# A change to a kernel

A Trainium2 kernel in raw Bass. Each change is traced through the code before it is run; then its result is given, and at the end why.

## The inputs

From the reference program:

~~~python
kernel_name = 'mk_gnn_ffn_d4_gnn_r32_9fc779'
~~~

The reference program's inputs, by name, type and shape:

~~~text
x: float32 [3125, 256]
src: int32 [50000]
dst: int32 [50000]
L0_gnn_W: float32 [4, 64, 256]
L0_gnn_attn: float32 [4, 128]
L0_ffn_gate_w: float32 [256, 8]
L0_ffn_gate_b: float32 [8]
L0_ffn_w1: float32 [8, 256, 1024]
L0_ffn_b1: float32 [8, 1024]
L0_ffn_w2: float32 [8, 1024, 256]
L0_ffn_b2: float32 [8, 256]
L1_gnn_W1: float32 [256, 256]
L1_gnn_b1: float32 [256]
L1_gnn_W2: float32 [256, 256]
L1_gnn_b2: float32 [256]
L1_gnn_wa1: float32 [256]
L1_gnn_ba1: float32 [1]
L1_gnn_wa2: float32 [256]
L1_gnn_ba2: float32 [1]
L1_ffn_Wg: float32 [8, 256]
L1_ffn_bg: float32 [8]
L1_ffn_W1: float32 [8, 1024, 256]
L1_ffn_b1: float32 [8, 1024]
L1_ffn_W2: float32 [8, 256, 1024]
L1_ffn_b2: float32 [8, 256]
L2_gnn_W: float32 [256, 256]
L2_gnn_b: float32 [256]
L2_ffn_gamma: float32 [256]
L2_ffn_beta: float32 [256]
L2_ffn_Wr: float32 [256, 8]
L2_ffn_br: float32 [8]
L2_ffn_W1: float32 [8, 256, 512]
L2_ffn_b1: float32 [8, 512]
L2_ffn_W2: float32 [8, 512, 256]
L2_ffn_b2: float32 [8, 256]
L3_gnn_w1: float32 [256, 256]
L3_gnn_b1: float32 [256]
L3_gnn_gamma: float32 [256]
L3_gnn_beta: float32 [256]
L3_gnn_w2: float32 [256, 256]
L3_gnn_b2: float32 [256]
L3_gnn_w_gcn: float32 [256, 256]
L3_gnn_b_gcn: float32 [256]
L3_ffn_Wg: float32 [256, 8]
L3_ffn_bg: float32 [8]
L3_ffn_W1: float32 [8, 256, 512]
L3_ffn_b1: float32 [8, 512]
L3_ffn_W2: float32 [8, 512, 256]
L3_ffn_b2: float32 [8, 256]
~~~

## The kernel

This version passes the check below. Parts that the changes do not touch are left out, as marked.

~~~python
from contextlib import ExitStack
import concourse.bass as bass
import concourse.mybir as mybir
ALU = mybir.AluOpType
ACT = mybir.ActivationFunctionType
AX = mybir.AxisListType.X
F32 = mybir.dt.float32
I32 = mybir.dt.int32
N = 3125
P = 128
T = -(-N // P)
NP = T * P
LAST = N - (T - 1) * P
U = 5
G = T // U
D = 256
H = D // 128
EDGES = 50000
HEADS = 4
HD = D // HEADS
EXPERTS = 8
SLOTS = 128
ROWS_X = NP + SLOTS
EXACT = 4095.0
FAR = 1e30
BIG = 3.0e38
EPS = 1e-5
B4 = 4
GATE_BIAS = {0: "L0_ffn_gate_b", 1: "L1_ffn_bg", 2: "L2_ffn_br", 3: "L3_ffn_bg"}
# ... lines 30 to 35 stand in the diff
    def __enter__(self):
        return self
    def sb(self, name, shape, dt=F32):
        return self.ctx.enter_context(self.nc.sbuf_tensor(f"{self.name}_{name}", shape, dt))
    def ps(self, name, shape=(128, 512)):
        return self.ctx.enter_context(self.nc.psum_tensor(f"{self.name}_{name}", list(shape), F32))
    def sem(self, name):
        s = self.nc.alloc_semaphore(f"{self.name}_{name}")
        self.sems.append(s)
        return s
# ... lines 46 to 50 left out
def turns(eng, body, last=G):
    body(0)
    with eng.Fori(1, last - 1) as g:
        body(g)
    body(last - 1)
def ago(g, k, n):
    return (g, k - n) if k >= n else (g - 1, k - n + U)
def bcast(row, parts):
    return bass.AP(tensor=row.tensor, offset=row.offset, ap=[[0, parts]] + [list(x) for x in row.ap])
class Kernel:
    def __init__(self, nc, inp, out):
        self.nc, self.inp, self.out = nc, inp, out
        self.ctx = ExitStack()
        def dram(name, shape):
            return nc.dram_tensor(name, shape, F32, kind="Internal").ap()
        self.adj = dram("adj", [NP, NP])
        self.adjT = dram("adjT", [NP, NP])
        self.xres = dram("xres", [3 * ROWS_X, D])
# ... lines 69 to 74 stand in the diff
            return self.ctx.enter_context(nc.sbuf_tensor(name, shape, dt))
        self.ident = sb("ident", [128, 128])
        self.norm = sb("norm", [P, T])
        self.norm_self = sb("norm_self", [P, T])
        self.upto = sb("upto", [P, P])
# ... lines 80 to 86 left out
        self.exact = sb("exact", [1, 1], I32)
        self.a_src = sb("a_src", [P, HEADS, T])
# ... lines 89 to 92 left out
        self.gidx = sb("gidx", [SLOTS, nb], I32)
        self.sidx = sb("sidx", [SLOTS, nb], I32)
        self.wslot = sb("wslot", [SLOTS, nb])
        self.eblk = sb("eblk", [1, nb // B4], I32)
def tiles_of(x):
    return x.rearrange("(t p) d -> p t d", p=P)
def constants(K):
    nc = K.nc
    with Phase(nc, "const") as ph:
        dumped = ph.sb("dumped", [SLOTS, 2, D])
        made, written = ph.sem("made"), ph.sem("written")
        with nc.Block() as block:
            @block.sync
            def _(e):
                e.dma_start(K.xres[0:N, :].rearrange("n d -> (n d)").rearrange("(a b) -> a b", a=P), K.inp["x"].rearrange("n d -> (n d)").rearrange("(a b) -> a b", a=P)).then_inc(written, 16)
                e.wait_ge(made, 1)
                e.dma_start(K.xres[N:NP, :], dumped[0:NP - N, 0, :]).then_inc(written, 16)
                e.dma_start(K.xres[NP:NP + SLOTS, :], dumped[:, 1, :]).then_inc(written, 16)
                e.wait_ge(written, 48)
            @block.gpsimd
            def _(e):
                approx = dict(allow_small_or_imprecise_dtypes=True)
# ... lines 115 to 120 left out
                e.affine_select(out=K.real[:], in_=K.real[:], compare_op=ALU.is_ge, fill=0.0, base=N - 1,
                                pattern=[[-P, T], [0, EXPERTS]], channel_multiplier=-1)
                e.affine_select(out=K.ident[:], in_=K.ident[:], compare_op=ALU.not_equal, fill=1.0, base=0,
                                pattern=[[-1, 128]], channel_multiplier=1)
                e.affine_select(out=K.upto[:], in_=K.upto[:], compare_op=ALU.is_ge, fill=0.0, base=0,
                                pattern=[[1, P]], channel_multiplier=-1)
# ... lines 127 to 133 left out
        self.eng, self.sem, self.n = eng, sem, 0
# ... lines 135 to 137 left out
    def settle(self):
        self.eng.wait_ge(self.sem, self.n)
def node_stats(e, link, x, st, mean, rstd, sq, diff, power, x_in=None, each=16):
# ... lines 141 to 154 left out
    link(e.scalar_tensor_tensor(out=rstd[:], in0=sq[:], scalar=0.25, in1=rstd[:], op0=ALU.mult, op1=ALU.add))
    link.settle()
    inverse_root(e, link, rstd, sq, diff, power)
def inverse_root(e, link, x, root, tmp, power):
    asked, given, n = power
    e.sem_inc(asked, 1)
# ... lines 161 to 175 left out
def load_x(e, K, x, x_in):
    for g in range(G):
        e.dma_start(x[:, g * U:(g + 1) * U, :], tiles_of(K.xres[0:NP, :])[:, g * U:(g + 1) * U, :]).then_inc(x_in[g], 16)
def project(K, layer, w, M, bias, finish_steps):
    nc = K.nc
    with Phase(nc, f"proj{layer}") as ph:
        F = finish_steps(K, ph)
# ... lines 183 to 197 left out
        xn_made, turned, xT_made, y_sum, y_made, step = (ph.sem(n) for n in ("xn_made", "turned", "xT_made", "y_sum", "y_made", "step"))
        finished, row_turned, row_made, stored, tile_done = (ph.sem(n) for n in ("finished", "row_turned", "row_made", "stored", "tile_done"))
        base = {}
        power = (ph.sem("var_ready"), ph.sem("rstd_ready"), 1)
        with nc.Block() as block:
            @block.sync
            def _(e):
# ... lines 205 to 207 left out
                if bias is not None:
                    e.dma_start(bsb[:], bcast(bias, P)).then_inc(w_in, 16)
# ... lines 210 to 234 left out
            def _(e):
                e.wait_ge(w_in, base["w"])
                def product(g, k):
                    t, s = g * U + k, SLOT[k]
                    e.wait_ge(xT_made, t + 1)
                    if not (isinstance(t, int) and t < 3):
                        e.wait_ge(y_made, t - BACK[k] + 1)
# ... lines 242 to 244 left out
                def body(g):
                    for k in range(U):
                        t, s = g * U + k, SLOT[k]
                        e.wait_ge(xn_made, t + 1)
                        if not (isinstance(t, int) and t < 3):
                            e.wait_ge(xT_made, t - BACK[k] + 1)
                        for h in range(H):
                            ins = e.transpose(xT_ps[s][:, h * P:(h + 1) * P], xn[:, k, h * 128:(h + 1) * 128], K.ident[0:P, 0:P])
                        ins.then_inc(turned, 1)
                        if not (isinstance(t, int) and t < 1):
                            product(*ago(g, k, 1))
# ... lines 256 to 262 left out
            def _(e):
                root_of(e, power, sq, rstd)
                def body(g):
                    for k in range(U):
                        t = g * U + k
                        s = SLOT[k]
                        e.wait_ge(turned, t + 1)
                        if not (isinstance(t, int) and t < 3):
                            e.wait_ge(y_sum, t - BACK[k] + 1)
                        e.copy(xT[:, s, :, :].rearrange("p h n -> p (h n)"), xT_ps[s][:, 0:H * P]).then_inc(xT_made, 1)
                turns(e, body)
            @block.vector
            def _(e):
                link = Chain(e, step)
                node_stats(e, link, x, st, mean, rstd, sq, diff, power, x_in)
                e.wait_ge(w_in, base["w"])
                def normalise(g, k):
                    t = g * U + k
                    if not (isinstance(t, int) and t < U):
                        e.wait_ge(turned, t - U + 1)
                        if added is not None:
                            e.wait_ge(added, t - U + 1)
                    e.tensor_scalar(xn[:, k, :], x[:, bass.ds(t, 1), :].rearrange("p a d -> p (a d)"), mean[:, bass.ds(t, 1)], rstd[:, bass.ds(t, 1)],
                                    ALU.subtract, ALU.mult).then_inc(xn_made, 1)
                def collect(g, k):
# ... lines 288 to 292 left out
                    if bias is None:
                        e.tensor_copy(o, y_ps[SLOT[k]][0:P, 0:M]).then_inc(y_made, 1)
                    else:
                        e.tensor_tensor(o, y_ps[SLOT[k]][0:P, 0:M], bsb[:], ALU.add).then_inc(y_made, 1)
# ... lines 297 to 304 left out
                def body(g):
                    for k in range(U):
                        normalise(g, k)
                        if not (isinstance(g, int) and g * U + k < 2):
                            collect(*ago(g, k, 2))
# ... lines 310 to 320 left out
                e.sem_inc(finished, 1)
# ... lines 322 to 350 left out
EP = 125
# ... lines 352 to 354 left out
DW = 32
WPT = P // DW
# ... lines 357 to 360 left out
def edge_ranges(K):
    nc = K.nc
    FP16 = mybir.dt.float16
    with Phase(nc, "rng") as ph:
# ... lines 365 to 387 left out
        loaded, made, valued, turned, step, ended, turned2, edged, turned3 = (
            ph.sem(n) for n in ("loaded", "made", "valued", "turned", "step", "ended", "turned2", "edged", "turned3"))
        with nc.Block() as block:
# ... lines 391 to 398 left out
            def _(e):
                approx = dict(allow_small_or_imprecise_dtypes=True)
                e.iota(number[:, 0, :], pattern=[[1, UROW]], base=1, channel_multiplier=UROW, **approx).then_inc(made, 1)
                e.iota(number[:, 1, :], pattern=[[-1, UROW]], base=ETILES, channel_multiplier=-UROW, **approx).then_inc(made, 1)
                e.iota(win_low[:], pattern=[[DW, NWIN]], base=0, channel_multiplier=0, **approx).then_inc(made, 1)
            @block.tensor
            def _(e):
                e.wait_ge(valued, 2)
                for i in range(2):
                    for b in range(4):
                        ins = e.transpose(tp[i][0:EP, b * ROWS:(b + 1) * ROWS], val[:, i, b * EP:(b + 1) * EP], K.ident[0:ROWS, 0:ROWS])
                    ins.then_inc(turned, 1)
# ... lines 411 to 420 left out
            def _(e):
# ... lines 422 to 433 left out
                e.tensor_scalar(val16[:], val[:, 1, :], -float(SHIFT), None, ALU.add).then_inc(rowed, 1)
# ... lines 435 to 441 left out
                e.sem_inc(windowed, 1)
# ... lines 443 to 452 left out
                e.sem_inc(ended, 1)
# ... lines 454 to 457 left out
                e.wait_ge(turned, 2)
# ... lines 459 to 496 left out
                e.sem_inc(edged, 1)
                e.wait_ge(turned3, 2)
                end, start, many, run, neg = (flat[:, i, :] for i in range(5))
                do(e.tensor_scalar(end, fl[0:1, 0:NWIN], 1.0, None, ALU.max))
                do(e.tensor_scalar(start, fl[0:1, NWIN:2 * NWIN], -1.0, float(ETILES), ALU.mult, ALU.add))
                do(e.tensor_scalar(neg, end, -1.0, None, ALU.add))
                do(e.tensor_tensor(start, start, neg, ALU.min))
                do(e.tensor_tensor(many, end, start, ALU.subtract))
                do(e.tensor_scalar(turns_n[:], many, float(QT - 1), None, ALU.add))
                do(e.tensor_scalar(turns_n[:], turns_n[:], QT.bit_length() - 1, None, ALU.arith_shift_right))
                do(e.tensor_copy(many, turns_n[:]))
                do(e.tensor_tensor_scan(run, one[:], many, 0.0, ALU.mult, ALU.add))
                do(e.tensor_tensor(run, run, many, ALU.subtract))
                do(e.scalar_tensor_tensor(out=end, in0=many, scalar=512.0, in1=start, op0=ALU.mult, op1=ALU.add))
                do(e.tensor_copy(K.range_i[:, 0, :], end))
                do(e.tensor_copy(K.range_i[:, 1, :], run))
def count_edges(K):
    nc = K.nc
    NB = 7
    BF16, FP16 = mybir.dt.bfloat16, mybir.dt.float16
    RING = 2
    widths = [min(4, T - 4 * b) for b in range(NB)]
    with Phase(nc, "cnt") as ph:
        lanes = ph.sb("lanes", [EP, P], FP16)
        cells = ph.sb("cells", [EP, 2 * HALF], FP16)
        offset = ph.sb("offset", [EP, NWIN])
        zero = ph.sb("zero", [EP, HALF], BF16)
        hot_src = ph.sb("hot_src", [EP, RING, QT, P], BF16)
        hot_cell = ph.sb("hot_cell", [EP, RING, QT, 2 * HALF], BF16)
# ... lines 526 to 538 stand in the diff
        root, tmp = ph.sb("root", [P, T]), ph.sb("tmp", [P, T])
# ... lines 540 to 547 stand in the diff
        laid = [ph.sem(f"laid{k}") for k in range(U)]
        adj3 = K.adj.rearrange("(t p) d -> p t d", p=P)
        BACKG = [1, 4, 4, 3, 3, 3, 3]
        def late(v, n):
            return not isinstance(v, int) or v >= n
        def back_by(g, k, n):
            return (g, k - n) if k >= n else (g - 1, k - n + U)
        def ranges_of(e, j, i):
            both = e.value_load(K.range_i[0:1, 0, bass.ds(WPT * j + i, 1)], min_val=0, max_val=512 * ETILES + ETILES - 1)
            return both & 511, both >> 9
        def earlier_of(e, j):
            return e.value_load(K.range_i[0:1, 1, bass.ds(WPT * j, 1)], min_val=0, max_val=ETILES * NWIN)
        def units_of(e, of_window, earlier, body):
            start, many = of_window
            with e.Fori(0, many) as q:
                body((start + q * QT).with_bounds(min_val=0, max_val=ETILES - 1), earlier + q)
        with nc.Block() as block:
            @block.gpsimd
            def _(e):
                approx = dict(allow_small_or_imprecise_dtypes=True)
                e.memset(blank[:], 0.0).then_inc(blank_made, 1)
# ... lines 569 to 574 stand in the diff
                    e.dma_start(a_row[:, h, :], bcast(K.rows_a[h], P)).then_inc(a_in, 16)
                e.wait_ge(blank_made, 1)
                for i in (1, 2):
                    e.dma_start(tiles_of(K.xres[i * ROWS_X:i * ROWS_X + NP, :]), blank[:].broadcast_to([P, T, D])).then_inc(blanked, 16)
                def keep_counts(g, k):
                    j = g * U + k
                    e.wait_ge(copied, NB * (j + 1))
                    e.sem_inc(seen, 1)
                    e.dma_start(K.adjT[bass.ds(j * P, P), :], cnt_sb[:, SLOT[k], :]).then_inc(kept[k], 16)
                def body(g):
                    for k in range(U):
                        j = g * U + k
                        e.wait_ge(stripped, 2 * WPT * (j + 1))
                        e.sem_inc(seen, 1)
                        e.dma_start(adj3[:, :, bass.ds(j * P, P)], strip[:, SLOT[k], :, :]).then_inc(laid[k], 16)
                        if late(j, 1):
                            keep_counts(*ago(g, k, 1))
                turns(e, body)
                keep_counts(G - 1, U - 1)
                for k in range(U):
                    e.wait_ge(kept[k], 16 * G)
                    e.wait_ge(laid[k], 16 * G)
                e.wait_ge(blanked, 32)
# ... lines 598 to 604 stand in the diff
                    if b == 0:
                        e.wait_ge(stripped, 2 * WPT * (j + 1))
                    if late(n, 3):
                        e.wait_ge(copied, n - BACKG[b] + 1)
                    for i in range(widths[b]):
                        ins = e.transpose(back[b % 3][0:P, i * P:(i + 1) * P], strip[:, SLOT[k], 4 * b + i, :], K.ident[:])
                    ins.then_inc(turned, 1)
                def body(g):
                    for k in range(U):
                        j = g * U + k
                        earlier = earlier_of(e, j)
                        for i in range(WPT):
                            w = WPT * j + i
                            of = ranges_of(e, j, i)
                            if late(w, 2):
                                e.wait_ge(stripped, 2 * (w - 1))
                            for h in range(2):
                                e.matmul(acc[i % 2][h][:, 0:HALF], zero[:, 0:P], zero[:, 0:HALF], start=True, stop=True)
                            def unit(t, p):
                                e.wait_ge(hot, p + 1)
                                at = bass.ds(p % RING, 1)
                                for n in range(QT):
                                    for h in range(2):
                                        ins = e.matmul(acc[i % 2][h][:, 0:HALF], hot_src[:, at, n, :].rearrange("p a d -> p (a d)"),
                                                       hot_cell[:, at, n, h * HALF:(h + 1) * HALF].rearrange("p a d -> p (a d)"), start=False, stop=False, skip_group_check=True)
                                ins.then_inc(used, 1)
# ... lines 631 to 636 stand in the diff
                                        turn_back(*ago(g, k, 1), b)
# ... lines 638 to 654 stand in the diff
                    if late(j, 3):
                        e.wait_ge(laid[kb], 16 * gb + 16)
                        e.wait_ge(turned, NB * (j - BACK[k] + 1))
                def copy_back(g, k, b):
                    j = g * U + k
# ... lines 660 to 666 stand in the diff
                def body(g):
                    for k in range(U):
                        j = g * U + k
                        strip_free(g, k)
                        for i in range(WPT):
                            e.wait_ge(counted, WPT * j + i + 1)
                            for h in range(2):
                                c0 = i * DW + h * DW // 2
                                e.copy(strip[:, SLOT[k], :, c0:c0 + DW // 2], acc[i % 2][h][:, 0:HALF].rearrange("p (t d) -> p t d", t=T)).then_inc(stripped, 1)
                            if late(j, 1):
# ... lines 677 to 719 stand in the diff
                            def unit(t, p):
                                e.wait_ge(used, p + 1)
                                into = bass.ds(p % RING, 1)
                                e.tensor_tensor(hot_src[:, into, :, :].rearrange("p a n d -> p (a n) d"), lanes[:].rearrange("p (a d) -> p a d", a=1).broadcast_to([EP, QT, P]),
                                                K.lane_of[:, bass.ds(t, QT)].rearrange("p (n a) -> p n a", a=1).broadcast_to([EP, QT, P]), ALU.is_equal)
                                for n in range(QT):
                                    ins = e.tensor_scalar(hot_cell[:, into, n, :].rearrange("p a d -> p (a d)"), cells[:], offset[:, bass.ds(w, 1)], K.key[:, bass.ds(t + n, 1)], ALU.add, ALU.is_equal)
# ... lines 727 to 737 stand in the diff
                link(e.tensor_tensor(t1[:], top[:], K.b_dst[:], ALU.add))
                link(e.tensor_scalar(t2[:], top[:], -0.5 * FAR, None, ALU.is_gt))
                link.settle()
                link(e.scalar_tensor_tensor(out=m[:], in0=t1[:], scalar=0.01, in1=t1[:], op0=ALU.mult, op1=ALU.max))
# ... lines 742 to 744 left out
                link(e.tensor_tensor(bm[:, 0, :, :], K.b_dst[:], m[:], ALU.subtract))
                link(e.scalar_tensor_tensor(out=bm[:, 1, :, :], in0=K.b_dst[:], scalar=0.01, in1=m[:], op0=ALU.mult, op1=ALU.subtract))
                link.settle()
                e.sem_inc(ready, 1)
# ... lines 749 to 754 left out
                link(e.tensor_reduce(top_all[:], acc[0][0][0:1, 0:P], AX, ALU.max))
                link.settle()
                link(e.tensor_scalar(K.exact[:], top_all[:], EXACT, None, ALU.is_le))
                link.settle()
def aggregate(K, layer, passes, matrix, M, feat_cols, weigh=None, scale=None):
    nc = K.nc
    F32R = mybir.dt.float32r
    E = EXPERTS
# ... lines 763 to 765 left out
    with Phase(nc, f"agg{layer}") as ph:
# ... lines 767 to 786 left out
        ps = [ph.ps(f"p{i}") for i in range(8)]
# ... lines 788 to 792 left out
        used, copied, tiled, x_made, rows_used = (ph.sem(n) for n in ("used", "copied", "tiled", "x_made", "rows_used"))
        exp_made, w_made, step = (ph.sem(n) for n in ("exp_made", "w_made", "step"))
        asked, given, xn_made, turned, xT_made, scored = (ph.sem(n) for n in ("asked", "given", "xn_made", "turned", "xT_made", "scored"))
# ... lines 796 to 799 left out
        for first, count, _ in WIDE:
# ... lines 801 to 811 left out
        with nc.Block() as block:
            @block.sync
            def _(e):
# ... lines 815 to 818 left out
                def store_x(q):
                    e.wait_ge(x_made, geometry(q)[0] + geometry(q)[1])
                    e.dma_start(rows_of(tiles_of(K.xres[0:NP, :]), q), rows_of(x, q)).then_inc(stored, 16)
# ... lines 822 to 825 left out
                for q in range(2):
                    first, count, chunks = geometry(q)
                    fc = feat_cols(passes[q])
                    def body(g):
                        for k in range(U):
                            t = g * U + k
                            i = q * T + t
                            if not (isinstance(i, int) and i < U):
                                e.wait_ge(used, i - U + 1)
                            e.dma_start(block_sb[:, k, 0:sum(chunks)], matrix[bass.ds(t * P, P), first * P:first * P + sum(chunks)]).then_inc(block_in[k], 16)
                            e.dma_start(feat[:, k, :], K.feat[bass.ds(t * P, P), fc:fc + 2 * M]).then_inc(block_in[k], 16)
                    body(0)
                    if q == 0:
                        for i in range(2):
                            e.dma_start(rows_of(x, i), rows_of(tiles_of(K.xres[0:NP, :]), i)).then_inc(x_in[i], 16)
# ... lines 841 to 856 left out
            def _(e):
                if not weigh:
                    exact = e.value_load(K.exact[0:1, 0:1], min_val=0, max_val=1)
                for q in range(2):
# ... lines 861 to 863 left out
                    def split_body(g):
                        for k in range(U):
# ... lines 866 to 878 left out
                            ins.then_inc(used, 1)
                    def body(g):
                        for k in range(U):
# ... lines 882 to 897 left out
                            ins.then_inc(used, 1)
# ... lines 899 to 905 left out
                    e.wait_ge(copied, 8 * (q + 1))
# ... lines 907 to 919 left out
                for p, of in enumerate(PAIRS):
# ... lines 921 to 926 left out
                    ins.then_inc(turned, 1)
# ... lines 928 to 931 left out
            def _(e):
                def evacuate(q):
                    e.wait_ge(used, T * (q + 1))
# ... lines 935 to 937 left out
                    for c, w in enumerate(geometry(q)[2]):
                        e.copy(sums[:, 0, c0:c0 + w], ps[c][0:M, 0:w]).then_inc(copied, 1)
# ... lines 940 to 944 left out
                def pair(p):
                    e.wait_ge(turned, p + 1)
# ... lines 947 to 950 left out
                for q in range(2):
# ... lines 952 to 955 left out
                    def body(g):
                        for k in range(U):
                            i = q * T + g * U + k
                            s = SLOT[k]
                            if not (isinstance(i, int) and i < 3):
                                e.wait_ge(used, i - BACK[k] + 1)
                            if weigh:
                                e.activation(wgt[:, s, 0:n], rows[:, q, 0:n], ACT.Sigmoid, bias=K.a2[:, bass.ds(g * U + k, 1)]).then_inc(exp_made, 1)
                            else:
                                e.wait_ge(block_in[k], 32 * (q * G + g) + 32)
                                e.copy(counts[:, s, 0:n], block_sb[:, k, 0:n]).then_inc(counts_made, 1)
                            if q == 1 and isinstance(g, int):
                                if (g, k) == (0, 0):
                                    evacuate(0)
                                if (g, k) == (G - 1, 0):
                                    root(0, 0)
                                if pre and (g, k) == (G - 1, 2):
                                    root(0, 1)
# ... lines 974 to 985 left out
            def _(e):
                link = Chain(e, step)
                def evacuate(q):
                    first, count, chunks = geometry(q)
                    e.wait_ge(used, T * (q + 1))
# ... lines 991 to 993 left out
                    for c, w in enumerate(chunks):
                        e.tensor_copy(sums[:, 1, c0:c0 + w], ps[4 + c][0:M, 0:w]).then_inc(copied, 1)
# ... lines 996 to 1078 left out
                    def body(g):
                        for k in range(U):
                            i, s = q * T + g * U + k, SLOT[k]
                            e.wait_ge(block_in[k], 32 * (q * G + g) + 32)
                            if weigh:
                                e.wait_ge(exp_made, i + 1)
                                e.tensor_tensor(wgt[:, s, 0:n], wgt[:, s, 0:n], block_sb[:, k, 0:n], ALU.mult).then_inc(w_made, 1)
                            else:
                                if not (isinstance(i, int) and i < 3):
                                    e.wait_ge(used, i - BACK[k] + 1)
                                e.tensor_scalar(top12[:, s, :].bitcast(I32), feat[:, k, :].bitcast(I32), -4096, None, ALU.bitwise_and).then_inc(split, 1)
                                e.wait_ge(split, 3 * i + 1)
                                e.tensor_copy(upper[:, s, :], top12[:, s, :]).then_inc(split, 1)
                                e.tensor_tensor(lower[:, s, :], feat[:, k, :], top12[:, s, :], ALU.subtract).then_inc(split, 1)
                            if q == 1 and isinstance(g, int):
                                between(g, k)
# ... lines 1095 to 1108 left out
CH = 4
# ... lines 1110 to 1115 left out
def edge_attention(K):
    nc = K.nc
    BF16, FP16 = mybir.dt.bfloat16, mybir.dt.float16
    V = 2 * HEADS
    DN = DENSE * P
    HF = HD + 1
    with Phase(nc, "att") as ph:
# ... lines 1123 to 1128 left out
        table = ph.sb("table", [P, T, V, 3], BF16)
# ... lines 1130 to 1135 left out
        hot = ph.sb("hot", [EP, 4, CH, P])
# ... lines 1137 to 1151 left out
        numbered, tabled, zeroed, x_in, stored, tick, passed = (ph.sem(n) for n in ("numbered", "tabled", "zeroed", "x_in", "stored", "tick", "passed"))
# ... lines 1153 to 1165 left out
        asked, given, xn_made, turned, xT_made, scored_x, gate_in = (ph.sem(n) for n in ("asked", "given", "xn_made", "turned", "xT_made", "scored_x", "gate_in"))
        xT_ps, lg_ps = lk
        def late(v, n=1):
            return not isinstance(v, int) or v >= n
# ... lines 1170 to 1187 left out
        def some(r):
# ... lines 1189 to 1199 left out
        with nc.Block() as block:
# ... lines 1201 to 1212 left out
                def body(r, dense, final):
                    if final:
                        return
                    for k in range(4):
                        c = 4 * r + k
                        e.wait_ge(gathered[k], 16 * CH * (r + 1))
                        e.sem_inc(tick, 1)
                        load_index(r + 1, k)
                        e.wait_ge(summed, c + 1)
                        e.sem_inc(tick, 1)
                        load_rows(r + 1, k)
# ... lines 1224 to 1235 left out
            def _(e):
                approx = dict(allow_small_or_imprecise_dtypes=True)
# ... lines 1238 to 1241 left out
                def body(r, dense, final):
                    for k in range(4):
                        c = 4 * r + k
                        e.wait_ge(index_in[k], 16 * (r + 1))
                        if late(c, 4):
                            e.wait_ge(msg_made, c)
                        e.sem_inc(tick, 1)
                        for i in range(CH):
                            e.indirect_dma_start(got[:, k, i, :], None, K.feat, bass.IndirectOffsetOnAxis(ap=index[:, k, i:i + 1], axis=0)).then_inc(gathered[k], 16)
# ... lines 1251 to 1303 left out
                def body(r, dense, final):
                    word = window_words(e, r, first_g)
                    for k in range(4):
                        c = 4 * r + k
                        if not (final and k >= 2):
                            look_up(c + 2, k + 2, word(k + 2))
                        gather_sums(c, k, word(k))
                        if dense == "both" and k == 1:
                            dense_sums(0 if isinstance(r, int) and r == 1 else 2 * r - 2, 1, r)
                        if dense == "both" and k == 3:
                            dense_sums(2 * r - 1, 0, r)
# ... lines 1315 to 1535 left out
        K.dst_col = ph.sb("dst_col", [EP, ETILES])
        K.src_lo, K.key = ph.sb("src_lo", [EP, ETILES]), ph.sb("key", [EP, ETILES + QT - 1])
        K.lane_of = ph.sb("lane_of", [EP, ETILES + QT - 1], mybir.dt.float16)
        K.src_i = ph.sb("src_i", [EP, ETILES], I32)
        K.range_i = ph.sb("range_i", [1, 2, NWIN], I32)
        K.win_i = ph.sb("win_i", [1, NCH], I32)
        K.first_g = ph.sb("first_g", [1, 2], I32)
        K.bm = ph.sb("bm", [P, 2, HEADS, T])
# ... lines 1544 to 1547 left out
def project_gate(K):
    def steps(K, ph):
        tmp = ph.sb("tmp", [P, U, 2, D])
        sums = ph.sb("sums", [P, 2, U])
        leaky, dotted, passed = ph.sem("leaky"), ph.sem("dotted"), ph.sem("passed")
# ... lines 1553 to 1582 left out
def project_mlp(K):
    nc = K.nc
    NC = len(CHUNKS)
    with Phase(nc, "mlp3") as ph:
# ... lines 1587 to 1606 left out
        xn_made, turned, xT_made, summed, h1_made, affine, relu_made, h2_made, y_made, finished = (
# ... lines 1608 to 1740 left out
def route(K, layer, choices, w_load):
# ... lines 1742 to 1744 left out
    NB = 32 if choices == 1 else 56
    E = EXPERTS
    first = layer == 0
    lg = K.lg
    with Phase(nc, f"route{layer}") as ph:
        eq, cand = (ph.sb(n, [P, T, E]) for n in ("eq", "cand"))
        oh = ph.sb("oh", [P, choices, T, E])
        top = ph.sb("top", [P, choices, T])
# ... lines 1753 to 1756 left out
        cnt, end, off = (ph.sb(n, [P, E]) for n in ("cnt", "end", "off"))
# ... lines 1758 to 1767 left out
        in_tile, tile_sum, table = (ph.ps(n) for n in ("in_tile", "tile_sum", "table"))
        step, exp_asked, exp_made, oh_made, ranked, hot_made, tabled = (
            ph.sem(n) for n in ("step", "exp_asked", "exp_made", "oh_made", "ranked", "hot_made", "tabled"))
        with nc.Block() as block:
# ... lines 1772 to 1796 left out
            def _(e):
# ... lines 1798 to 1892 left out
                tok, w_, used = (table[:, i * NB:(i + 1) * NB] for i in range(3))
# ... lines 1894 to 1896 left out
                if layer >= 2:
                    odd = free[:].rearrange("p (b i) -> p b i", i=2)[:, :, 1]
                    do(e.tensor_scalar(odd, odd, float((layer - 1) * ROWS_X), None, ALU.add))
                do(e.tensor_tensor(K.sidx[:, 0:NB], free[:], tok, ALU.add))
def experts(K, layer, choices, F, func):
    nc = K.nc
    NB = 32 if choices == 1 else 56
    FB = F // 512
    FC = F // 128
    E = EXPERTS
    TN = NB // B4
    first = layer == 0
    inp = K.inp
    with Phase(nc, f"ffn{layer}") as outer:
# ... lines 1911 to 1919 left out
        with Phase(nc, f"blk{layer}") as ph:
# ... lines 1921 to 1933 left out
            WAYS = 2 if layer >= 2 else 1
            scattered = [ph.sem(f"scattered{i}") for i in range(WAYS)]
            tick, turned, xT_made, passed = (ph.sem(n) for n in ("tick", "turned", "xT_made", "passed"))
            h_sum, h_act, y_sum, y_biased, y_made, guard = (
                ph.sem(n) for n in ("h_sum", "h_act", "y_sum", "y_biased", "y_made", "guard"))
            def late(v, n=1):
                return not isinstance(v, int) or v >= n
# ... lines 1941 to 1945 left out
            with nc.Block() as block:
                @block.sync
                def _(e):
                    def body(g):
                        of = experts_of(e, g)
                        for s in range(B4):
                            b = g * B4 + s
                            if late(b, B4):
                                e.wait_ge(h_act, FC * (b - B4 + 1))
                                e.sem_inc(passed, 1)
                            e.dma_start(w1[:, s, :], inp[f"L{layer}_w1b"][bass.ds(of[s], 1), :, :].rearrange("a p f -> p (a f)")).then_inc(w1_in[s], 16)
                    loop(e, body)
                @block.gpsimd
                def _(e):
                    bound = e.to_reg(3 * ROWS_X - 1)
# ... lines 1961 to 1967 left out
                    for b in range(NB):
# ... lines 1969 to 1974 left out
                        e.indirect_dma_start(K.xres, bass.IndirectOffsetOnAxis(ap=K.sidx[:, b:b + 1], axis=0), y[:, b % B4, :], None,
                                             bounds_check=bound, oob_is_err=True, compute_op=ALU.add).then_inc(scattered[b % WAYS], 16)
# ... lines 1977 to 2011 left out
                    def body(g):
                        of = experts_of(e, g)
                        for s in range(B4):
                            b = g * B4 + s
                            if not (isinstance(g, int) and b + 2 >= NB):
                                turn_x(b + 2, (s + 2) % B4, g + (s + 2) // B4)
                            if not (isinstance(g, int) and b + 1 >= NB):
                                expand(b + 1, (s + 1) % B4, g + (s + 1) // B4)
                            contract(b, s % 2, of[s])
                    loop(e, body)
                @block.scalar
                def _(e):
                    def body(g):
                        for s4 in range(B4):
                            b, s = g * B4 + s4, s4 % 2
                            if late(b, 2):
                                e.wait_ge(y_sum, b - 1)
                            for c in range(FC):
                                if c % 4 == 0:
                                    e.wait_ge(h_sum, FB * b + c // 4 + 1)
                                e.activation(hidT[:, s, c, :], h_ps[s][c // 4][:, (c % 4) * 128:(c % 4 + 1) * 128], func,
                                             bias=w1[:, s4, H * F + c:H * F + c + 1]).then_inc(h_act, 1)
# ... lines 2034 to 2120 left out
    K = Kernel(nc, inp, out)
# ... lines 2122 to 2125 left out
def layouts(a):
# ... lines 2127 to 2145 left out
    for i, (n1, n2) in enumerate((("w1", "w2"), ("W1", "W2"), ("W1", "W2"), ("W1", "W2"))):
# ... lines 2147 to 2149 left out
        F = w1.shape[2]
# ... lines 2151 to 2163 left out
~~~

## The check

Each version is built for the chip and then run in the instruction-level simulator with its race detector on. The run must end, and the outputs must be finite and agree with the reference within bounds. A version can fail by a data race, a semaphore race, a deadlock, NaN or inf, wrong values, a read of memory that it has not written, or a refusal by the build. The simulator fills memory that was never written with NaN and refuses most reads of bytes that still belong to an earlier tile.

## Change 1, to the kernel above

~~~diff
--- before.py
+++ after.py
@@ -30,6 +30,10 @@
 SLOT = [0, 1, 2, 0, 1]
 BACK = [2, 2, 5, 3, 3]
 RANGES = [(0, 13, [4, 3, 3, 3]), (13, 12, [3, 3, 3, 3])]
+PLACES = 2 * NP
+SPAN = 250
+SPANS = -(-PLACES // SPAN)
+BATCHES = [(0, 10), (10, 15), (15, 20), (20, 25)]
 class Phase:
     def __init__(self, nc, name):
         self.nc, self.name, self.sems, self.ctx = nc, name, [], ExitStack()
@@ -69,6 +73,7 @@
         self.xn = dram("xn", [NP, D])
         self.feat = dram("feat", [NP, HEADS * (HD + 1)])
         self.rows_a = dram("rows_a", [HEADS, NP])
+        self.ordered = [dram(f"ordered{h}", [PLACES, 1]) for h in range(HEADS)]
         self.dst_row = nc.dram_tensor("dst_row", [100, 500], mybir.dt.float16, kind="Internal").ap()
         self.row_a1 = dram("row_a1", [1, NP])
         def sb(name, shape, dt=F32):
@@ -526,13 +531,19 @@
         strip = ph.sb("strip", [P, 3, T, P])
         cnt_sb = ph.sb("counts", [P, 3, NP])
         a_row = ph.sb("a_row", [P, HEADS, NP])
-        gone = ph.sb("gone", [P, NP])
-        junk = ph.sb("junk", [P, 2, NP], BF16)
-        far = ph.sb("far", [P, 1])
+        mask = ph.sb("mask", [P, U, T, P], BF16)
+        power = ph.sb("power", [P, T, HEADS, SPANS], mybir.dt.int16)
+        away = ph.sb("away", [P, 10 * HEADS, SPANS])
+        spans = ph.sb("spans", [P, HEADS, SPANS])
+        less, minus = ph.sb("less", [P, HEADS, T]), ph.sb("minus", [P, HEADS, T])
+        place, place_i = ph.sb("place", [P, T, HEADS]), ph.sb("place_i", [P, T, HEADS], I32)
+        bits_i = ph.sb("bits_i", [P, HEADS, SPANS], I32)
+        bits, based = ph.sb("bits", [P, HEADS, SPANS]), ph.sb("based", [P, HEADS, SPANS])
+        found = ph.sb("found", [P, T, HEADS], I32)
+        lowest = ph.sb("lowest", [P, PLACES // P])
         blank = ph.sb("blank", [P, 1, D])
         blank_made, blanked = ph.sem("blank_made"), ph.sem("blanked")
         top = ph.sb("top", [P, HEADS, T])
-        top_j = ph.sb("top_j", [P, U, HEADS])
         degp = ph.sb("degp", [P, T, NB])
         m, t1, t2 = (ph.sb(n, [P, HEADS, T]) for n in ("m", "t1", "t2"))
         bm = K.bm
@@ -540,8 +551,24 @@
         deg_top, top_all = ph.sb("deg_top", [P, 1]), ph.sb("top_all", [1, 1])
         acc = [[ph.ps(f"acc{i}{h}") for h in range(2)] for i in range(2)]
         back = [ph.ps(f"back{i}") for i in range(3)]
-        a_in, hot, used, counted, stripped, turned, copied, gone_made, top_made, top_put = (
-            ph.sem(n) for n in ("a_in", "hot", "used", "counted", "stripped", "turned", "copied", "gone_made", "top_made", "top_put"))
+        highest = ph.ps("highest")
+        a_in, hot, used, counted, stripped, turned, copied, mask_made, weighed, decoded = (
+            ph.sem(n) for n in ("a_in", "hot", "used", "counted", "stripped", "turned", "copied", "mask_made", "weighed", "decoded"))
+        compared, negated, placed, power_made, lowest_made, lowest_in, table_in, scanned, table_out, fetched = (
+            ph.sem(n) for n in ("compared", "negated", "placed", "power_made", "lowest_made", "lowest_in", "table_in", "scanned", "table_out", "fetched"))
+        worked = ph.sem("worked")
+        scattered = [ph.sem(f"scattered{h}") for h in range(HEADS)]
+        table = a_row[0:HEADS, :, :].rearrange("p h n -> p (h n)")
+        BY_SIGN = (0, 1)
+        BY_LESS = (2, 3)
+        CATCH_UP = {(0, 0): 15, (0, 2): 16, (1, 0): 17, (1, 2): 18, (2, 0): 19, (2, 2): 20, (3, 0): 21, (3, 2): 22, (4, 2): 23}
+        DECODE_AT = {(0, 2): 15, (1, 0): 16, (1, 2): 17, (2, 0): 18, (2, 2): 19, (3, 0): 20, (3, 2): 21, (4, 0): 22}
+        def ranks_at(k, i, heads):
+            if k >= len(BATCHES):
+                return []
+            every = [(t, h) for t in range(*BATCHES[k]) for h in heads]
+            n = -(-len(every) // WPT)
+            return every[i * n:(i + 1) * n]
         numbered, seen, passed, step, ready, zeroed, row_turned, asked, given = (
             ph.sem(n) for n in ("numbered", "seen", "passed", "step", "ready", "zeroed", "row_turned", "asked", "given"))
         kept = [ph.sem(f"kept{k}") for k in range(U)]
@@ -569,6 +596,32 @@
                 e.iota(lanes[:], pattern=[[1, P]], base=0, channel_multiplier=0, **approx).then_inc(numbered, 1)
                 e.iota(cells[:].rearrange("p (h t d) -> p h t d", h=2, t=T), pattern=[[DW * DW // 2, 2], [1, T], [DW, DW // 2]], base=0, channel_multiplier=0, **approx).then_inc(numbered, 1)
                 e.iota(offset[:], pattern=[[DW * DW, NWIN]], base=0, channel_multiplier=0, **approx).then_inc(numbered, 1)
+                e.iota(spans[:], pattern=[[0, HEADS], [SPAN, SPANS]], base=0, channel_multiplier=0, **approx).then_inc(numbered, 1)
+                e.memset(lowest[:], -FAR).then_inc(lowest_made, 1)
+                e.wait_ge(lowest_made, 1)
+                for h in range(HEADS):
+                    e.dma_start(K.ordered[h].rearrange("(a b) o -> a (b o)", a=P), lowest[:]).then_inc(lowest_in, 16)
+                e.wait_ge(lowest_in, 16 * HEADS)
+                bound = e.to_reg(PLACES - 1)
+                for n, (first, end) in enumerate(BATCHES):
+                    e.wait_ge(placed, n + 1)
+                    for t in range(first, end):
+                        for h in range(HEADS):
+                            if t > 0:
+                                e.wait_ge(scattered[h], 16 * t)
+                            e.indirect_dma_start(K.ordered[h], bass.IndirectOffsetOnAxis(ap=place_i[:, t, h:h + 1], axis=0), K.a_src[:, h, t:t + 1], None,
+                                                 bounds_check=bound, oob_is_err=True).then_inc(scattered[h], 16)
+                for h in range(HEADS):
+                    e.wait_ge(scattered[h], 16 * T)
+                    e.dma_start(table[h:h + 1, 0:PLACES], K.ordered[h].rearrange("a o -> o a")).then_inc(table_in, 16)
+                e.wait_ge(scanned, 1)
+                for h in range(HEADS):
+                    e.dma_start(K.ordered[h].rearrange("a o -> o a"), table[h:h + 1, PLACES:2 * PLACES]).then_inc(table_out, 16)
+                e.wait_ge(table_out, 16 * HEADS)
+                for j in range(T):
+                    e.wait_ge(decoded, j + 2)
+                    for h in range(HEADS):
+                        e.indirect_dma_start(top[:, h, j:j + 1], None, K.ordered[h], bass.IndirectOffsetOnAxis(ap=found[:, j, h:h + 1], axis=0)).then_inc(fetched, 16)
             @block.sync
             def _(e):
                 for h in range(HEADS):
@@ -598,7 +651,16 @@
             @block.tensor
             def _(e):
                 e.sem_inc(used, RING)
+                e.sem_inc(weighed, 1)
                 e.wait_ge(zeroed, 1)
+                def weigh(g, k):
+                    j = g * U + k
+                    e.wait_ge(mask_made, j + 1)
+                    e.wait_ge(power_made, len(BATCHES))
+                    e.wait_ge(decoded, j + 1)
+                    for t in range(T):
+                        ins = e.matmul(highest[:, 0:HEADS * SPANS], mask[:, k, t, :], power[:, t, :, :].rearrange("p h s -> p (h s)").bitcast(BF16), start=t == 0, stop=t == T - 1)
+                    ins.then_inc(weighed, 1)
                 def turn_back(g, k, b):
                     j = g * U + k
                     n = NB * j + b
@@ -631,6 +693,11 @@
                             units_of(e, of, earlier, unit)
                             earlier = earlier + of[1]
                             e.matmul(acc[i % 2][1][:, 0:2], zero[:, 0:P], zero[:, 0:2], start=False, stop=True, skip_group_check=True).then_inc(counted, 1)
+                            if isinstance(g, int) and g == G - 1:
+                                if (k, i) in CATCH_UP:
+                                    weigh(*divmod(CATCH_UP[k, i], U))
+                            elif i == 1 and late(j, U):
+                                weigh(g - 1, k)
                             if late(j, 1):
                                 for b in (2 * i, 2 * i + 1):
                                     if b < NB:
@@ -638,17 +705,21 @@
                 turns(e, body)
                 for b in range(NB):
                     turn_back(G - 1, U - 1, b)
+                weigh(G - 1, U - 1)
                 e.wait_ge(ready, 1)
                 e.transpose(acc[0][0][0:1, 0:P], deg_top[:], K.ident[0:P, 0:P]).then_inc(row_turned, 1)
             @block.scalar
             def _(e):
-                e.wait_ge(zeroed, 2)
+                e.wait_ge(a_in, 16 * HEADS)
+                e.wait_ge(negated, 1)
                 def mark(g, k):
                     j = g * U + k
-                    if late(j, 1):
-                        e.wait_ge(top_made, HEADS * j)
-                    e.wait_ge(copied, NB * (j + 1))
-                    e.activation(gone[:], cnt_sb[:, SLOT[k], :], ACT.Relu, bias=far[:], scale=-FAR).then_inc(gone_made, 1)
+                    e.wait_ge(stripped, 2 * WPT * (j + 1))
+                    if late(j, U - 1):
+                        e.wait_ge(weighed, j - U + 2)
+                    if isinstance(j, int) and j == U - 2:
+                        e.wait_ge(placed, len(BATCHES))
+                    e.activation(mask[:, k, :, :].rearrange("p t d -> p (t d)"), strip[:, SLOT[k], :, :].rearrange("p t d -> p (t d)"), ACT.Sign).then_inc(mask_made, 1)
                 def strip_free(g, k):
                     j = g * U + k
                     kb, gb = (k - BACK[k]) % U, g if k - BACK[k] >= 0 else g - 1
@@ -660,7 +731,6 @@
                     kb, gb = (k - BACK[k]) % U, g if k - BACK[k] >= 0 else g - 1
                     if b == 0 and late(j, 3):
                         e.wait_ge(kept[kb], 16 * gb + 16)
-                        e.wait_ge(gone_made, j - BACK[k] + 1)
                     e.wait_ge(turned, NB * j + b + 1)
                     e.activation(cnt_sb[:, SLOT[k], 4 * b * P:4 * b * P + widths[b] * P], back[b % 3][0:P, 0:widths[b] * P],
                                  ACT.Copy, accum_out=degp[:, bass.ds(j, 1), b]).then_inc(copied, 1)
@@ -677,43 +747,75 @@
                                 for b in (2 * i, 2 * i + 1):
                                     if b < NB:
                                         copy_back(*ago(g, k, 1), b)
-                            if i == 2 and late(j, 2):
-                                mark(*ago(g, k, 2))
+                            if i == 1 and late(j, 1):
+                                mark(*ago(g, k, 1))
+                            if isinstance(g, int) and g == 0:
+                                for t, h in ranks_at(k, i, BY_SIGN):
+                                    e.activation(mask[:, U - 1, :, :].rearrange("p t d -> p (t d)"), a_row[:, h, :], ACT.Sign, bias=minus[:, h, t:t + 1], accum_out=less[:, h, t:t + 1]).then_inc(compared, 1)
                 turns(e, body)
-                mark(G - 1, U - 2)
+                mark(G - 1, U - 1)
                 for b in range(NB):
                     copy_back(G - 1, U - 1, b)
-                mark(G - 1, U - 1)
                 root_of(e, (asked, given, 1), root, K.norm)
                 root_of(e, (asked, given, 2), root, K.norm_self)
             @block.vector
             def _(e):
                 link = Chain(e, step)
                 e.memset(zero[:], 0.0).then_inc(zeroed, 1)
-                e.memset(far[:], FAR).then_inc(zeroed, 1)
-                e.wait_ge(numbered, 3)
-                def maximum(g, k, h):
+                e.sem_inc(decoded, 1)
+                e.tensor_scalar(minus[:], K.a_src[:], -1.0, None, ALU.mult).then_inc(negated, 1)
+                e.wait_ge(numbered, 4)
+                e.wait_ge(a_in, 16 * HEADS)
+                def places(n):
+                    first, end = BATCHES[n]
+                    e.wait_ge(compared, len(BY_SIGN) * end)
+                    m = end - first
+                    link(e.tensor_scalar(place[:, first:end, 0:2], less[:, 0:2, first:end].rearrange("p h t -> p t h"), -1.0, float(NP), ALU.mult, ALU.add))
+                    link(e.tensor_scalar(place[:, first:end, 2:4], less[:, 2:4, first:end].rearrange("p h t -> p t h"), 2.0, 1.0, ALU.mult, ALU.add))
+                    link.settle()
+                    e.tensor_copy(place_i[:, first:end, :], place[:, first:end, :]).then_inc(placed, 1)
+                    some = away[:, 0:m * HEADS, :]
+                    link(e.tensor_tensor(some, place[:, first:end, :].rearrange("p t (h a) -> p (t h) a", a=1).broadcast_to([P, m * HEADS, SPANS]),
+                                         spans[:, 0:1, :].broadcast_to([P, m * HEADS, SPANS]), ALU.subtract))
+                    link.settle()
+                    link(e.scalar_tensor_tensor(out=some, in0=some, scalar=float(SPAN), in1=some, op0=ALU.is_le, op1=ALU.mult))
+                    link.settle()
+                    e.tensor_scalar(power[:, first:end, :, :].rearrange("p t h s -> p (t h) s"), some, 0.0, 128.0, ALU.max, ALU.mult).then_inc(power_made, 1)
+                def decode(g, k):
                     j = g * U + k
-                    if h == 0:
-                        if isinstance(j, int) and j == 0:
-                            e.wait_ge(a_in, 16 * HEADS)
-                        e.wait_ge(gone_made, j + 1)
-                        e.sem_inc(passed, 1)
-                    if h >= 2 or late(j, 1):
-                        e.wait_ge(top_made, HEADS * j + h - 1)
-                        e.sem_inc(passed, 1)
-                    e.tensor_tensor_reduce(junk[:, h % 2, :], a_row[:, h, :], gone[:], 1.0, -FAR, ALU.subtract, ALU.max,
-                                           top_j[:, k, h:h + 1]).then_inc(top_made, 1)
-                    if h == HEADS - 1:
-                        e.wait_ge(top_made, HEADS * (j + 1))
-                        e.tensor_copy(top[:, :, bass.ds(j, 1)].rearrange("p h a -> p (h a)"), top_j[:, k, :]).then_inc(top_put, 1)
+                    e.wait_ge(weighed, j + 2)
+                    e.tensor_scalar(bits_i[:].rearrange("p h s -> p (h s)"), highest[:, 0:HEADS * SPANS].bitcast(I32), 23, None, ALU.arith_shift_right).then_inc(worked, 1)
+                    e.wait_ge(worked, 4 * j + 1)
+                    e.sem_inc(passed, 1)
+                    e.tensor_copy(bits[:], bits_i[:]).then_inc(worked, 1)
+                    e.wait_ge(worked, 4 * j + 2)
+                    e.sem_inc(passed, 1)
+                    e.scalar_tensor_tensor(out=based[:], in0=bits[:], scalar=0.0, in1=spans[:], op0=ALU.is_gt, op1=ALU.mult).then_inc(worked, 1)
+                    e.wait_ge(worked, 4 * j + 3)
+                    e.sem_inc(passed, 1)
+                    e.tensor_tensor(bits[:], bits[:], based[:], ALU.add).then_inc(worked, 1)
+                    e.wait_ge(worked, 4 * j + 4)
+                    e.sem_inc(passed, 1)
+                    e.tensor_reduce(found[:, bass.ds(j, 1), :].rearrange("p a h -> p (a h)"), bits[:], AX, ALU.max).then_inc(decoded, 1)
                 def body(g):
                     for k in range(U):
                         j = g * U + k
                         for i in range(WPT):
                             w = WPT * j + i
-                            if late(j, 3):
-                                maximum(*ago(g, k, 3), i)
+                            if isinstance(g, int) and g == 0:
+                                for t, h in ranks_at(k, i, BY_LESS):
+                                    link(e.tensor_scalar(mask[:, U - 2, :, :].rearrange("p t d -> p (t d)"), a_row[:, h, :], K.a_src[:, h, t:t + 1], 0.0, ALU.is_lt, ALU.add, accum_out=less[:, h, t:t + 1]))
+                                if i == 0 and 0 < k <= len(BATCHES):
+                                    link.settle()
+                                    places(k - 1)
+                            if isinstance(g, int) and g == 1 and (k, i) == (1, 0):
+                                e.wait_ge(table_in, 16 * HEADS)
+                                e.tensor_tensor_scan(table[:, PLACES:2 * PLACES], table[:, 0:PLACES], table[:, 0:PLACES], -FAR, ALU.max, ALU.max).then_inc(scanned, 1)
+                            if isinstance(g, int) and g == G - 1:
+                                if (k, i) in DECODE_AT:
+                                    decode(*divmod(DECODE_AT[k, i], U))
+                            elif i == 2 and late(j, U):
+                                decode(g - 1, k)
                             if i == 0:
                                 earlier = earlier_of(e, j)
                             of = ranges_of(e, j, i)
@@ -727,11 +829,15 @@
                                 ins.then_inc(hot, 1)
                             units_of(e, of, earlier, unit)
                             earlier = earlier + of[1]
-                turns(e, body)
-                for k in (U - 3, U - 2, U - 1):
-                    for h in range(HEADS):
-                        maximum(G - 1, k, h)
-                e.wait_ge(top_put, T)
+                body(0)
+                body(1)
+                with e.Fori(2, G - 1) as g:
+                    body(g)
+                body(G - 1)
+                for k in (U - 2, U - 1):
+                    decode(G - 1, k)
+                e.wait_ge(fetched, 16 * HEADS * T)
+                e.wait_ge(copied, NB * T)
                 link(e.tensor_reduce(K.deg[:], degp[:], AX, ALU.add))
                 link.settle()
                 link(e.tensor_reduce(deg_top[:], K.deg[:], AX, ALU.max))
~~~

### Trace

1. Hunks in order.
 - Constants: PLACES = 6400, SPAN = 250, SPANS = 26, BATCHES.
 - Kernel: DRAM `ordered[h]`, [6400, 1].
 - Buffers: `gone`, `junk`, `far`, `top_j` go; `mask`, `power`, `away`, `spans`, `less`, `minus`, `place`, `place_i`, `bits*`, `based`, `found`, `lowest` come.
 - PSUM and semaphores: one bank `highest`, new semaphores, `table` aliasing `a_row[0:4]`, schedules CATCH_UP and DECODE_AT.
 - GpSimd: iota of spans, fill, scatter, table round trip, gathers.
 - Tensor: `weigh`. Scalar: `mark` becomes a Sign of `strip`, plus ranking; the `gone_made` wait goes.
 - Vector: ranking, `places`, scan, `decode`, trip 1 unrolled, new final waits.

2. Space. PSUM: 4 `acc` + 3 `back` + 1 `highest` = 8 banks; 4*26 = 104 fp32 columns fit one bank. Removed: gone 12800 and junk 12800. Growth is about 19 KB. `QT` and several persistent buffers are in omitted lines, so no total can be formed; the residual risk stays open.

3. Are the ranks right? By sign, with r lower, e equal and g higher, the sum is g - r, and `place = 3200 - less = 2r + e`, from 1 to 6399. By less, place = 2r + 1, again 1 to 6399. Distinct values differ by at least 2. `bound` is 6399, so every scatter is in range. Equal values share an index within one DMA, but each writer carries the same value, so whichever lands is right. Closed.

4. Are the powers encodable? x = place - 250s; `is_le` then `mult` zeroes x above 250, and max with 0 drops negatives. x*128 is at most 32000, inside int16, and as bf16 bits it is exponent x with zero mantissa: at most 2^123. Distinct powers spaced by two cannot carry into another exponent. A tie of e adds floor(log2 e), which is below the gap to the next place. The prefix maximum then returns the same value at that index. Overflow to exponent 255 would need some 32 masked neighbours tied at x = 250; nothing printed suggests that. With no neighbour `found` is 0, and since places start at 1 the scan leaves -FAR there, which `top > -0.5*FAR` handles as before.

5. Orientation. `strip` is [source lane, source tile, destination], as `adj3` stores it. With `mask[:, k, t, :]` as lhsT, K is the source and M the destination; rhs `power[:, t]` is indexed by the same source. Output [destination, (h s)] matches `top[:, h, j]`. Operands are both bf16. A shift of the PSUM word by 23 reads the exponent, output int32 in SBUF. Legal, closed.

6. First uses. `spans` is written by GpSimd before the fourth `numbered`, and Vector waits for 4. `minus` is ordered by `negated`. `lowest` is waited before the fill, and the fill (64) before scatter. Tiles scatter one after another through `scattered[h]`. `place_i` is under `placed`. All four `power` batches are under `power_made >= 4`. `degp` is now covered by `wait_ge(copied, NB * T)`. `top` is complete at `fetched` 16*4*25 = 1600.

7. Does `table` overwrite `a_row` while it is being ranked? Scalar reads: `places(3)` waits `compared >= 2*25 = 50`. Vector reads: `link.settle()` precedes `places(3)`. GpSimd loads the table only after scatters that need `placed >= 4`. Scan waits `table_in` 64 and writes the other half; the stores follow `scanned`, the gathers follow `table_out`. Closed by that chain.

8. Mask slots. Scalar's scratch is slot 4, Vector's is slot 3. `mark(0,3)` in window 4 waits `placed >= 4`, issued by Vector at window 4, i = 0, needing only Scalar ranks from window 3: no cycle. `mark(4)` follows Scalar's own junk writes and waits `weighed >= 1`, met by the initial increment. `mark(5)` waits 2, meaning tile 0 is weighed, in Tensor window 5 at i = 1, before Scalar's window 6. Slot reuse is safe.

9. Back-to-back scratch writes on one engine: the Scalar ranks write slot 4 repeatedly with no wait, and Vector ranks slot 3. The removed code alternated `junk` and waited. Is this an unordered pair? Nothing reads the scratch; the Trainium skill gives strict FIFO for both queues and reports stale results only for read after write, with a DRAIN after a Vector op. Two writes of dead data change no value. How the detector treats such a pair is not in the printed lines, so a small doubt remains.

10. Trips of weigh and decode. g = 1: Tensor weighs tile 0 at window 5, i = 1; Vector decodes it at i = 2, waiting `weighed >= 2`. Tensor's i = 1 units need only hot tiles issued before. Weigh(1) waits `decoded >= 2`, met by decode(0). Middle, g = 3: tiles 10 to 14. Last: weigh 15 at (0,0), decode 15 at (0,2) ahead of the hot units, weigh 16 at (0,2) after them; decode 16 at (1,0), weigh 17 at (1,0). This continues to weigh 22 at (3,2), decode 22 at (4,0), weigh 23 at (4,2). After the loop decode(23) brings decoded to 25, weigh(24) asks 25, and decode(24) asks weighed 26 = 1 + 25. Balanced.

11. Marks in the last trip: mark(22), window 23 i = 1, wants weighed 19, i.e. tile 17, done at window 21. Mark(24) wants 21, tile 19, done at (2,0). Weigh 22 at (3,2) needs that mark, whose preceding `copy_back` depends on Tensor transposes of i = 1. No cycle.

12. Decode's bank and temporaries: weigh(j) waits `decoded >= j+1`, so decode(j-1) has read `highest`. Each RAW has a `worked` wait: 4j+1 to 4j+4 with four increments per tile. Gathers wait `decoded >= j+2`, which includes decode(j) despite the initial increment.

13. Scalar now reads `strip` and later overwrites it. Slot 0: mark(3) in window 4, write in window 5. `strip_free` waits for all turns of tile 3, and before the write Scalar waits `counted >= 21`, which Tensor gives only after waiting `stripped >= 38`, a copy Scalar issued after the mark. The removed `gone_made` wait guarded only `gone`'s read of `cnt_sb`, now absent.

14. Weighing: no certain fault was found. The riskiest new access is the table loaded over `a_row`, closed by `compared`, `settle` and `placed`. Remaining doubts are the unformed SBUF total and the unwaited scratch overwrites. The forecast is that the version passes.

Verdict before the run: it passes the check (chance of passing: 72 in 100).

### Result

The version failed with a data race.

~~~text
RaceCondition: Single-core race (core 0)
WRITE(cnt_mask) without proper synchronization with prior op WRITE(cnt_mask) which is DVE instruction #184, but this WRITE is only synchronized with DVE instructions through #181.
Prior Instruction I-10691 : DVE TensorScalarPtr wait:S[cnt_a_in]>=64 out=[dt.bfloat16@cnt_mask_set+9600:[[16000, 128], [1, 3200]], dt.float32@cnt_less_set+50:[[100, 128], [1, 1]]] in=[dt.float32@cnt_a_row_set+6400:[[12800, 128], [1, 3200]], dt.float32@a_src_set+50:[[100, 128], [1, 1]], 0] op0=AluOpType.is_lt reverse0=False op1=AluOpType.add reverse1=False apply_transpose=False is_tensor_scalar_addr=False is_scalar_tensor_tensor=False is_tensor_tensor_scan=False negate_second_output=False  update:S[cnt_step]++1
Current Instruction I-10692 : DVE TensorScalarPtr out=[dt.bfloat16@cnt_mask_set+9600:[[16000, 128], [1, 3200]], dt.float32@cnt_less_set+75:[[100, 128], [1, 1]]] in=[dt.float32@cnt_a_row_set+9600:[[12800, 128], [1, 3200]], dt.float32@a_src_set+75:[[100, 128], [1, 1]], 0] op0=AluOpType.is_lt reverse0=False op1=AluOpType.add reverse1=False apply_transpose=False is_tensor_scalar_addr=False is_scalar_tensor_tensor=False is_tensor_tensor_scan=False negate_second_output=False  update:S[cnt_step]++1
~~~

## Why change 1 failed

Another version passed the same check. Against the failing version (the hunks that bear on the fault; 2 others are left out):

~~~diff
--- before.py
+++ after.py
@@ -559,14 +559,16 @@
         worked = ph.sem("worked")
         scattered = [ph.sem(f"scattered{h}") for h in range(HEADS)]
         table = a_row[0:HEADS, :, :].rearrange("p h n -> p (h n)")
-        BY_SIGN = (0, 1)
-        BY_LESS = (2, 3)
+        def by_sign(t, h):
+            return h < 2 or (h == 2 and t % 2 == 0)
+        def signs_ahead(t, h=0):
+            return 2 * t + (t + 1) // 2 + h
         CATCH_UP = {(0, 0): 15, (0, 2): 16, (1, 0): 17, (1, 2): 18, (2, 0): 19, (2, 2): 20, (3, 0): 21, (3, 2): 22, (4, 2): 23}
         DECODE_AT = {(0, 2): 15, (1, 0): 16, (1, 2): 17, (2, 0): 18, (2, 2): 19, (3, 0): 20, (3, 2): 21, (4, 0): 22}
-        def ranks_at(k, i, heads):
+        def ranks_at(k, i, sign):
             if k >= len(BATCHES):
                 return []
-            every = [(t, h) for t in range(*BATCHES[k]) for h in heads]
+            every = [(t, h) for t in range(*BATCHES[k]) for h in range(HEADS) if by_sign(t, h) == sign]
             n = -(-len(every) // WPT)
             return every[i * n:(i + 1) * n]
         numbered, seen, passed, step, ready, zeroed, row_turned, asked, given = (
@@ -750,7 +752,9 @@
                             if i == 1 and late(j, 1):
                                 mark(*ago(g, k, 1))
                             if isinstance(g, int) and g == 0:
-                                for t, h in ranks_at(k, i, BY_SIGN):
+                                for t, h in ranks_at(k, i, True):
+                                    if t > 0 or h > 0:
+                                        e.wait_ge(compared, signs_ahead(t, h))
                                     e.activation(mask[:, U - 1, :, :].rearrange("p t d -> p (t d)"), a_row[:, h, :], ACT.Sign, bias=minus[:, h, t:t + 1], accum_out=less[:, h, t:t + 1]).then_inc(compared, 1)
                 turns(e, body)
                 mark(G - 1, U - 1)
@@ -803,7 +810,8 @@
                         for i in range(WPT):
                             w = WPT * j + i
                             if isinstance(g, int) and g == 0:
-                                for t, h in ranks_at(k, i, BY_LESS):
+                                for t, h in ranks_at(k, i, False):
+                                    link.settle()
                                     link(e.tensor_scalar(mask[:, U - 2, :, :].rearrange("p t d -> p (t d)"), a_row[:, h, :], K.a_src[:, h, t:t + 1], 0.0, ALU.is_lt, ALU.add, accum_out=less[:, h, t:t + 1]))
                                 if i == 0 and 0 < k <= len(BATCHES):
                                     link.settle()
~~~

In `ranks_at(k, i, BY_LESS)` the Vector loop issues one `link(e.tensor_scalar(mask[:, U - 2, :, :] ...` per (t, h), and each writes its unused full-width result over the same scratch, mask slot 3. The message's pair is (0, 2) and (0, 3). Both outputs start at `cnt_mask_set+9600`, which is 3 × 3200, while the `less` columns differ (50 and 75). The first op bumps `cnt_step`, but the second carries no wait, so it is synchronised only through #181 while the prior write is #184.

The rule comes from the message: two Vector writes of the same bytes need a wait or an explicit drain between them, although they run on one engine. It does not reach every engine: the accumulating matmuls into `acc[i % 2][h]` have no wait between them in the version that passes. The old `junk` met it with alternating halves and `e.wait_ge(top_made, HEADS * j + h - 1)`.

The repair puts `link.settle()` before each Vector rank. It also moves head 2 of the even tiles to Scalar, but other Vector ranks, such as (1, 2) and (1, 3), still follow each other in slot 3, so the wait is what orders them. It also puts `e.wait_ge(compared, signs_ahead(t, h))` before each Scalar rank after the first; those ranks share slot 4 in the same way (that pair was not run to a report).

Only the checker objects. No instruction reads the scratch values. `link.settle()` and `compared >= 50` precede the fourth `placed`, for which `mark(0, 3)` waits before real masks go into slots 3 and 4. The order of the dead writes therefore changes no result, and the waits satisfy the check rather than save a value.

The trace in hindsight. Step 9 reached the exact place, "Vector ranks slot 3", and noted that the removed code "alternated `junk` and waited". It then argued from dead data and a strict FIFO queue that no value changes, and left the race detector's view of the pair as only "a small doubt". The Trainium skill's FIFO and DRAIN statements concern how the engine runs.

The printed code held the evidence. `junk[:, h % 2, :]` had two halves and a wait two operations back, although `junk` too was never read. Such a wait serves only write after write on one engine. The new code has one slot, no alternation, and `link.settle()` only before `places`.

Step 8 is thin as well. FIFO order after Scalar's "own junk writes" does not protect `mark(0, 4)`. What does is a wait: the earlier `placed` wait in `mark(0, 3)`, which rests on `compared >= 50`, covers those writes, and so does the `stripped` wait in `mark(0, 4)` itself. Step 14 listed the scratch overwrites as a doubt but still forecast a pass. The trace named no other fault.

To carry over. When a change sends the discarded full-width output of repeated accumulating ops to one scratch buffer, look for a semaphore wait or an explicit drain between each two writes, even if both run on the Vector engine and nothing reads the buffer; the repair gives the Scalar ranks the same wait. A wait removed along with an old scratch buffer shows what the checker asked for.
